# Earlier, split load of the first channel pair's rows, and Toeplitz matmuls of that pair moved into the opening slot

A Trainium2 kernel in raw Bass, reviewed for correctness before it was run.

## The reference

~~~python
import numpy as np
import jax
import jax.numpy as jnp
def _softmax(x, axis=-1):
    return jax.nn.softmax(x, axis=axis)
def _gelu(x):
    return jax.nn.gelu(x, approximate=True)
def _silu(x):
    return jax.nn.silu(x)
def _sigmoid(x):
    return jax.nn.sigmoid(x)
def _layernorm(x, axis=-1, eps=1e-05):
    m = jnp.mean(x, axis=axis, keepdims=True)
    v = jnp.var(x, axis=axis, keepdims=True)
    return (x - m) / jnp.sqrt(v + eps)
def _scatter_add(tgt, idx, src, axis=0):
    return tgt.at[idx].add(src)
def _segment_sum(src, seg, n):
    return jax.ops.segment_sum(src, seg, n)
kernel_name = 'mk_cond_resid_d2_seqx_r2_135c8f'
def setup_inputs(seed: int=0):
    np.random.seed(seed)
    _w = jnp.asarray
    def _rec_inputs():
        import jax
        import jax.numpy as jnp
        _rk = jax.random.key(seed)
        x = -7.109e-05 + 0.9999 * jax.random.normal(jax.random.fold_in(_rk, 1), (64, 128, 2048), jnp.float32)
        _lenS = 128 - jax.random.randint(jax.random.fold_in(_rk, 7), (64,), 0, max(1, 128 // 4) + 1, jnp.int32)
        _lenS2 = 128 - jax.random.randint(jax.random.fold_in(_rk, 8), (64,), 0, max(1, 128 // 4) + 1, jnp.int32)
        itok_B_0_15 = jax.random.randint(jax.random.fold_in(_rk, 11), (64,), 0, 16, jnp.int32)
        itok_B_78_3631 = jax.random.randint(jax.random.fold_in(_rk, 12), (64,), 78, 1816, jnp.int32)
        return (x, itok_B_0_15, itok_B_78_3631)
    x, itok_B_0_15, itok_B_78_3631 = _rec_inputs()
    def _L0_cond_setup():
        import jax, jax.numpy as jnp
        import numpy as np
        B, C, T = (64, 128, 2048)
        S, D = (16, 128)
        key = jax.random.key(seed)
        k1, k2, k3 = jax.random.split(key, 3)
        x = jax.random.normal(k1, (B, C, T), dtype=jnp.float32)
        condition = jax.random.randint(k2, (B,), 0, S, dtype=jnp.int64)
        bound = float(np.sqrt(6.0 / C))
        weights = jax.random.uniform(k3, (S, C, D), dtype=jnp.float32, minval=-bound, maxval=bound)
        return {'x': x, 'condition': condition, 'weights': weights}
    _L0_cond_all = _L0_cond_setup()
    _L0_cond_in = {k: v for k, v in _L0_cond_all.items() if k in ('weights',)}
    del _L0_cond_all
    def _L1_cond_setup():
        import math
        import jax, jax.numpy as jnp
        import numpy as np
        B, H, N, L = (16, 128, 64, 2048)
        DT_MIN, DT_MAX = (0.001, 0.1)
        def _get_kernel(log_dt, C, log_A_real, A_imag, length):
            dt = jnp.exp(log_dt)
            Cc = C[..., 0] + 1j * C[..., 1]
            A = -jnp.exp(log_A_real) + 1j * A_imag
            dtA = A * dt[:, None]
            Ct = Cc * (jnp.exp(dtA) - 1.0) / A
            P = dtA[:, :, None] * jnp.arange(length, dtype=jnp.float32)
            K = 2.0 * jnp.einsum('hn,hnl->hl', Ct, jnp.exp(P)).real
            return K
        key = jax.random.key(seed)
        ks = jax.random.split(key, 5)
        u = jax.random.normal(ks[0], (B, H, L), dtype=jnp.float32)
        log_dt = jax.random.uniform(ks[1], (H,), dtype=jnp.float32) * (math.log(DT_MAX) - math.log(DT_MIN)) + math.log(DT_MIN)
        C = jax.random.normal(ks[2], (H, N, 2), dtype=jnp.float32)
        log_A_real = jnp.log(0.5 * jnp.ones((H, N), dtype=jnp.float32))
        A_imag = math.pi * jnp.broadcast_to(jnp.arange(N, dtype=jnp.float32), (H, N))
        D = jax.random.normal(ks[3], (H,), dtype=jnp.float32)
        length = jax.random.randint(ks[4], (B,), 1, L + 1, dtype=jnp.int32)
        return {'u': u, 'log_dt': log_dt, 'C': C, 'log_A_real': log_A_real, 'A_imag': A_imag, 'D': D, 'length': length}
    _L1_cond_all = _L1_cond_setup()
    _L1_cond_in = {k: v for k, v in _L1_cond_all.items() if k in ('log_dt', 'C', 'log_A_real', 'A_imag', 'D')}
    del _L1_cond_all
    return {'x': x, 'itok_B_0_15': itok_B_0_15, 'itok_B_78_3631': itok_B_78_3631, 'L0_cond_weights': _L0_cond_in['weights'], 'L1_cond_log_dt': _L1_cond_in['log_dt'], 'L1_cond_C': _L1_cond_in['C'], 'L1_cond_log_A_real': _L1_cond_in['log_A_real'], 'L1_cond_A_imag': _L1_cond_in['A_imag'], 'L1_cond_D': _L1_cond_in['D']}
def reference(x, itok_B_0_15, itok_B_78_3631, L0_cond_weights, L1_cond_log_dt, L1_cond_C, L1_cond_log_A_real, L1_cond_A_imag, L1_cond_D):
    import jax
    import jax.numpy as jnp
    def _L0_cond_ref(x, condition, weights):
        import jax, jax.numpy as jnp
        import numpy as np
        B, C, T = (64, 128, 2048)
        S, D = (16, 128)
        W = weights[condition]
        return jnp.einsum('bct,bcd->bdt', x, W)
    def _L1_cond_ref(u, log_dt, C, log_A_real, A_imag, D, length):
        import math
        import jax, jax.numpy as jnp
        import numpy as np
        B, H, N, L = (16, 128, 64, 2048)
        DT_MIN, DT_MAX = (0.001, 0.1)
        def _get_kernel(log_dt, C, log_A_real, A_imag, length):
            dt = jnp.exp(log_dt)
            Cc = C[..., 0] + 1j * C[..., 1]
            A = -jnp.exp(log_A_real) + 1j * A_imag
            dtA = A * dt[:, None]
            Ct = Cc * (jnp.exp(dtA) - 1.0) / A
            P = dtA[:, :, None] * jnp.arange(length, dtype=jnp.float32)
            K = 2.0 * jnp.einsum('hn,hnl->hl', Ct, jnp.exp(P)).real
            return K
        Bq, Hq, Lq = u.shape
        K = _get_kernel(log_dt, C, log_A_real, A_imag, Lq)
        n = 2 * Lq
        kf = jnp.fft.rfft(K, n=n)
        uf = jnp.fft.rfft(u, n=n)
        y = jnp.fft.irfft(uf * kf[None], n=n)[..., :Lq]
        y = y + u * D[:, None]
        mask = (jnp.arange(Lq)[None, :] < length[:, None]).astype(u.dtype)
        return y * mask[:, None, :]
    x = x + _L0_cond_ref(x, itok_B_0_15, L0_cond_weights)
    x = x + _L1_cond_ref(x, L1_cond_log_dt, L1_cond_C, L1_cond_log_A_real, L1_cond_A_imag, L1_cond_D, itok_B_78_3631)
    return x
_drawn_inputs = setup_inputs
def setup_inputs(seed=0):
    import zlib
    import numpy as np
    out = dict(_drawn_inputs(seed))
    spreads = {'L1_cond_log_A_real': (-0.6931471824645996, 0.2)}
    factors = {}
    for name, (base, spread) in spreads.items():
        noise = np.random.default_rng([zlib.crc32(name.encode()), seed]).standard_normal(out[name].shape)
        drawn = base * np.exp(spread * noise) if base else spread * noise
        out[name] = jnp.asarray(drawn.astype(out[name].dtype))
    for name, factor in factors.items():
        out[name] = (out[name] * factor).astype(out[name].dtype)
    return out
~~~

## The kernel before

This version passed the check below.

Parts that the change does not touch are left out, as marked.

~~~python
import math
from contextlib import ExitStack
import concourse.bass as bass
from concourse import mybir
F32 = mybir.dt.float32
F16 = mybir.dt.float16
I32 = mybir.dt.int32
U8 = mybir.dt.uint8
ALU = mybir.AluOpType
ACT = mybir.ActivationFunctionType
P = 128
NB, H, T = 64, 128, 2048
NC = 16
NM = 64
Q = 256
NJ = T // Q
JJ = 2
NG = NJ // JJ
ROWS = JJ * NB
HT = H // 2
NS = 9
US = 8.0
KS = 256.0
ROUND = 1.5 * 2.0 ** 23
TWO_PI_HI = 6.28125
TWO_PI_LO = 2 * math.pi - TWO_PI_HI
LN2_HI = 0.693359375
LN2_LO = math.log(2.0) - LN2_HI
KROW = 3 * P
MUL, ADD, SUB = ALU.mult, ALU.add, ALU.subtract
TAPS = 30
PIECES = 5
BRIDGE = 9
RUNUP = 20
LENGTHS = 8
TURN = 44
WAVES = 5
XS = 6
STAGES = 4
KEPT, HELD, BOTH = 10, 4, 1
KEPT_PLACES = (8, 9, 4, 5, 6, 7, 0, 1, 2, 3)
SPLIT_FROM = NB - KEPT - HELD
HELD_FROM, BOTH_FROM = NB - HELD, NB - BOTH
RING = 6
EARLY = 16
PAIRS = H // 2
UN = 4
PEELED = 3
LOOPS = (PAIRS - 4 - PEELED + 1) // UN
def ap(t, offset, dims, parts=P, first=0):
    width = 1
    for n in t.shape[1:]:
        width *= n
    return bass.AP(t, offset + first * width, [[width, parts]] + [list(d) for d in dims])
def build(nc, x, cond, length, w_in, log_dt, c_in, log_a, a_im, d_in, out):
    u_dram = nc.dram_tensor("u_scratch", [H, ROWS, NG, Q], F32, kind="Internal")
    k_dram = nc.dram_tensor("k_scratch", [H, 2, KROW], F16, kind="Internal")
    ctx = ExitStack()
    with ctx:
        def sb(name, shape, dt, where=ctx):
            return where.enter_context(nc.sbuf_tensor(name, shape, dt))
        def sem(name):
            return ctx.enter_context(nc.semaphore(name))
        cond_sb = sb("cond_sb", [1, NB], I32)
        len_i = sb("len_i", [P, 1], I32)
        len_f = sb("len_f", [P, NG + 1], F32)
        row_i = sb("row_i", [P, 1], I32)
        row_f = sb("row_f", [P, 1], F32)
        pad = sb("pad", [P, 8], F32)
        d_col = sb("d_col", [P, 1], F32)
        act_in = sb("act_in", [P, 1], F32)
        ident = sb("ident", [P, P], F32)
# ... lines 73 to 80 left out
        w_f = sb("w_f", [P, NC, H], F32, mixing)
        x_f = [sb(f"x_f{i}", [P, T], F32, mixing) for i in range(XS - 2)]
        w_buf = [sb(f"w_buf{i}", [P, H], F32, mixing) for i in range(XS)]
        x_f += [sb(f"x_f{i}", [P, T], F32, mixing) for i in range(XS - 2, XS)]
        stage = [sb(f"stage{i}", [P, JJ, NG, Q], F32, mixing) for i in range(STAGES)]
        mixing.close()
        rows = ExitStack()
        u_row = [sb(f"u_row{i}", [P, 2, NG, Q], F32, rows) for i in range(3)]
        u_t = [sb(f"u_t{i}", [P, 2, 2, 2, NG * ROWS], F16, rows) for i in range(2)]
        sb("rows_pad", [P, (XS - 2) * T + (XS + NC) * H - (3 * 2 * NG * Q + 2 * 4 * NG * ROWS)], F32, rows)
        u_row += [sb("u_row3", [P, 2, NG, Q], F32, rows)]
        u_t += [sb("u_t2", [P, 2, 2, 2, NG * ROWS], F16, rows)]
        kept = [sb(f"kept{i}", [P, NG, Q], F32, rows) for i in range(KEPT)]
        rows.close()
        sb("mixing_bytes", [P, XS * T + (XS + NC) * H + KEPT * NG * Q], F32)
        making = ExitStack()
        waves = sb("waves", [P, 2 * NS + 1, H], F32, making)
# ... lines 98 to 107 left out
        tables = ExitStack()
        st_sb = [sb(f"st_sb{i}", [P, 2, 2, NG * ROWS], F16, tables) for i in range(2)]
        g_x = [sb(f"g_x{i}", [P, 2, Q], F32, tables) for i in range(2)]
        g_y = [sb(f"g_y{i}", [P, 2, Q], F32, tables) for i in range(2)]
        g_sb = [sb(f"g_sb{i}", [P, 2, 2, Q], F16, tables) for i in range(4)]
        gt_sb = [sb(f"gt_sb{i}", [P, 2, 2, 2, P], F16, tables) for i in range(2)]
        lam_sb = [sb(f"lam_sb{i}", [P, 2, 2, 2, NM], F16, tables) for i in range(2)]
        toep = [sb(f"toep{i}", [P, 2, 2, Q], F16, tables) for i in range(4)]
        u_t += [sb("u_t3", [P, 2, 2, 2, NG * ROWS], F16, tables)]
        tables.close()
        sb("making_bytes", [P, 9728 + 2 * NG * Q], F32)
# ... lines 119 to 130 left out
        ring_s = ExitStack()
        ring = [sb(f"ring{i}", [P, NG, Q], F32, ring_s) for i in range(RING)]
        ring_s.close()
        outs = ExitStack()
        x_t = [sb("x_t0", [P, 2, 2, NG * ROWS], F16, outs)]
        o_last = sb("o_sb3", [P, NG, Q], F32, outs)
        x_t += [sb("x_t1", [P, 2, 2, NG * ROWS], F16, outs)]
        o_sb = [sb(f"o_sb{i}", [P, NG, Q], F32, outs) for i in range(3)] + [o_last]
        outs.close()
        sb("shaping_bytes", [P, H * 16 + 256 + NS + 1 + 13 * H + 1 + P + 2 * HT * 16], F32)
        bank = ctx.enter_context(nc.psum_tensor("bank", [P, 8, 512], F32))
        s_in = [sem(f"s_in{i}") for i in range(5)]
        s_const, s_tr, s_dve, s_pool = (sem(n) for n in ("s_const", "s_tr", "s_dve", "s_pool"))
        s_turn, s_wave, s_abs = (sem(n) for n in ("s_turn", "s_wave", "s_abs"))
        s_tab, s_msk, s_zero = (sem(n) for n in ("s_tab", "s_msk", "s_zero"))
        s_km, s_kh, s_kl, s_kd = (sem(n) for n in ("s_km", "s_kh", "s_kl", "s_kd"))
        s_x = [sem(f"s_x{i}") for i in range(XS)]
        s_w = sem("s_w")
        s_mm, s_ev = sem("s_mm"), sem("s_ev")
        s_us = [sem(f"s_us{i}") for i in range(STAGES)]
        s_ring = [sem(f"s_ring{i}") for i in range(RING)]
        s_early, s_late, s_last, s_kept = (sem(n) for n in ("s_early", "s_late", "s_last", "s_kept"))
        s_ev_dve = sem("s_ev_dve")
        s_row = [[sem(f"s_row{i}_{h}") for h in range(2)] for i in range(4)]
        s_store = [sem(f"s_store{i}") for i in range(4)]
        s_t = [sem(f"s_t{i}") for i in range(4)]
        s_ut, s_uh, s_ul = (sem(n) for n in ("s_ut", "s_uh", "s_ul"))
        s_gx, s_gs, s_gh, s_g, s_go, s_lam = (
            sem(n) for n in ("s_gx", "s_gs", "s_gh", "s_g", "s_go", "s_lam"))
        s_gt = [sem(f"s_gt{i}") for i in range(2)]
        s_gturn = sem("s_gturn")
        s_st, s_sth, s_stl = (sem(n) for n in ("s_st", "s_sth", "s_stl"))
        s_xt, s_tz = sem("s_xt"), sem("s_tz")
        s_out, s_y, s_ov = (sem(n) for n in ("s_out", "s_y", "s_ov"))
        block = ctx.enter_context(nc.Block())
        class Chain:
            def __init__(self, eng, s):
                self.eng, self.s, self.n = eng, s, 0
            def __call__(self, ins):
                ins.then_inc(self.s, 1)
                self.n += 1
                self.eng.wait_ge(self.s, self.n)
        def slots(eng, body):
            for c in range(PAIRS + 2):
                body(0, c)
        def has(i, c):
            return not isinstance(i, int) or 0 <= c < PAIRS
        def half_buffer(n, j):
            if n < HELD_FROM:
                return kept[KEPT_PLACES[n - SPLIT_FROM]] if j else ring[(n - SPLIT_FROM) % RING]
            if j:
                return ring[(n - SPLIT_FROM) % RING]
            k = n - HELD_FROM
            t = x_f[XS - HELD // 2 + k // 2]
            return ap(t, k % 2 * NG * Q, [[Q, NG], [1, Q]])
        def split_halves(n):
            return [1] if n < HELD_FROM else [0] if n < BOTH_FROM else [0, 1]
        def wait(eng, s, value):
            if not isinstance(value, int) or value > 0:
                eng.wait_ge(s, value)
        def at(j):
            return (j % NG * JJ + j // NG) * NB
        def state(t, part, j):
            return ap(t, part * NG * ROWS + at(j), [[2 * NG * ROWS, 2], [1, NB]])
        def new_state(j):
            return bank[:, 0:2, at(j - 1):at(j - 1) + NB]
        def store_last(eng, j, v):
            eng.wait_ge(s_ov, 4 * PAIRS - 1 + v)
            dst = bass.AP(out.tensor, (H - 1) * T + j * NG * Q + v * 2 * Q, [[H * T, NB], [1, 2 * Q]])
            eng.dma_start(dst, o_sb[3][j * NB:(j + 1) * NB, 2 * v:2 * v + 2, :].rearrange("p g t -> p (g t)"))\
                .then_inc(s_store[3], 16)
        @block.sync
        def _(sp):
            sp.dma_start(cond_sb[:, :], cond.rearrange("(a b) -> a b", a=1)).then_inc(s_in[3], 16)
            sp.dma_start(w_f[:, :, :], w_in.rearrange("s c d -> c s d")).then_inc(s_in[2], 16)
            def load_x(n):
                wait(sp, s_mm, n - XS + 1)
                sp.dma_start(x_f[n % XS][:, :], x[n, :, :]).then_inc(s_x[n % XS], 16)
            def store_u(n, s):
                dst = bass.AP(u_dram, n * NG * Q, [[ROWS * NG * Q, H], [NB * NG * Q, JJ], [1, NG * Q]])
                sp.dma_start(dst, stage[n % STAGES][:, :, :, :].rearrange("p j a t -> p j (a t)")).then_inc(s, 16)
            def store_half(n, j, first, last, s):
                dst = bass.AP(u_dram, (first * ROWS + j * NB + n) * NG * Q, [[ROWS * NG * Q, last - first], [1, NG * Q]])
                sp.dma_start(dst, half_buffer(n, j)[first:last, :, :].rearrange("p a t -> p (a t)")).then_inc(s, 16)
            load_x(0)
            sp.dma_start(nat[0][:, 0:NM], log_a[:, :]).then_inc(s_in[0], 16)
            sp.dma_start(nat[0][:, NM:P], log_a[:, :]).then_inc(s_in[0], 16)
            sp.dma_start(nat[1][:, 0:NM], a_im[:, :]).then_inc(s_in[0], 16)
            sp.dma_start(nat[1][:, NM:P], a_im[:, :]).then_inc(s_in[0], 16)
            sp.dma_start(nat[2][:, 0:P], c_in.rearrange("h n c -> h (n c)")).then_inc(s_in[0], 16)
            sp.dma_start(nat[2][:, P:2 * P], c_in.rearrange("h n c -> h (n c)")).then_inc(s_in[0], 16)
            sp.dma_start(logs[:, 0, :], log_dt.partition_broadcast(P)).then_inc(s_in[1], 16)
            for n in range(1, XS):
                load_x(n)
            for n in range(NB):
                if 1 <= n <= NB - XS:
                    load_x(n + XS - 1)
                if n == LENGTHS:
                    for j in range(JJ):
                        sp.dma_start(len_i[j * NB:(j + 1) * NB, :], length.rearrange("(b a) -> b a", a=1),
                                     allow_slow_non_contiguous=True).then_inc(s_in[4], 16)
                    sp.dma_start(d_col[:, :], d_in.rearrange("(h a) -> h a", a=1)).then_inc(s_in[4], 16)
                sp.wait_ge(s_ev, 2 * (n + 1) if n < NB - 1 else 2 * NB - 1)
                if n < SPLIT_FROM:
                    store_u(n, s_us[n % STAGES])
                    continue
                for j in range(JJ):
                    if j in split_halves(n):
                        if (n, j) == (NB - 1, 1):
                            sp.wait_ge(s_ev_dve, 1)
                        store_half(n, j, 0, EARLY, s_early)
                for j in range(JJ):
                    if j not in split_halves(n):
                        store_half(n, j, 0, H, s_ring[(n - SPLIT_FROM) % RING])
            def load_u(i, c, h):
                wait(sp, s_ov, 4 * (UN * i + c - 4) + 2 * h + 2)
                sp.dma_start(u_row[c % 4][:, h, :, :].rearrange("p g q -> p (g q)"),
                             bass.AP(u_dram, (2 * (UN * i + c) + h) * (ROWS * NG * Q), [[NG * Q, ROWS], [1, NG * Q]]))\
                    .then_inc(s_row[c % 4][h], 16)
            def load_toeplitz(i, c):
                wait(sp, s_out, 4 * (UN * i + c - 3))
                src = bass.AP(k_dram, (UN * i + c) * (4 * KROW), [[1, P], [KROW, 4], [1, Q]])
                sp.dma_start(toep[c % 4][:, :, :, :].rearrange("p h a t -> p (h a) t"), src)\
                    .then_inc(s_t[c % 4], 16)
            def transpose_g(i, c):
                for lo in (0, NM):
                    sp.dma_start(gt_sb[c % 2][:, :, :, :, lo:lo + NM].rearrange("p h a b m -> p (h a b) m"),
                                 g_sb[c % 4][NM - lo:P - lo, :, :, :].rearrange("p h a t -> p (h a t)"),
                                 transpose=True).then_inc(s_gt[c % 2], 16)
            def store_out(i, c, h):
                o = 2 * (c % 2) + h
                if (c, h) == (PAIRS - 1, 1):
                    for v in range(2):
                        store_last(sp, 0, v)
                    return
                sp.wait_ge(s_ov, 4 * (UN * i + c) + 2 * h + 2)
                for j in range(JJ):
                    dst = bass.AP(out.tensor, (2 * (UN * i + c) + h) * T + j * NG * Q, [[H * T, NB], [1, NG * Q]])
                    sp.dma_start(dst, o_sb[o][j * NB:(j + 1) * NB, :, :].rearrange("p g t -> p (g t)"))\
                        .then_inc(s_store[o], 16)
            for r in range(STAGES):
                sp.wait_ge(s_us[r], 16 * len(range(r, SPLIT_FROM, STAGES)))
            for r in range(RING):
                sp.wait_ge(s_ring[r], 16 * len(range(r, BOTH_FROM - SPLIT_FROM, RING)))
            sp.wait_ge(s_early, 16 * (KEPT + HELD + BOTH))
            load_u(0, 0, 0)
            load_u(0, 0, 1)
            sp.wait_ge(s_kd, 80)
            load_toeplitz(0, 0)
            for h in range(2):
                load_u(0, 1, h)
            load_toeplitz(0, 1)
            def slot(i, c):
                if c == 1:
                    sp.wait_ge(s_late, 16 * HELD)
                if c == EARLY // 2 - 2:
                    sp.wait_ge(s_kept, 16 * KEPT)
                if has(i, c + 2) and c > 0:
                    load_u(i, c + 2, 0)
                if has(i, c + 1) and c > 0:
                    wait(sp, s_st, 7 * (UN * i + c) - 6)
                    sp.sem_inc(s_go, 1)
                    sp.wait_ge(s_g, 4 * (UN * i + c + 2))
                    sp.sem_inc(s_go, 1)
                    transpose_g(i, c + 1)
                if has(i, c - 2):
                    store_out(i, c - 2, 1)
                if c == 0:
                    for n in (NB - 2, NB - 1, NB - 4, NB - 3):
                        store_half(n, 0, EARLY, H, s_late)
                    load_u(i, c + 2, 0)
                if has(i, c + 2):
                    load_u(i, c + 2, 1)
                    load_toeplitz(i, c + 2)
                if c == 0:
                    store_half(NB - 1, 1, EARLY, H, s_last)
                elif c < EARLY // 2 - 2:
                    for n in range(SPLIT_FROM + 2 * c - 2, SPLIT_FROM + 2 * c):
                        store_half(n, 1, EARLY, H, s_kept)
                if has(i, c - 1):
                    store_out(i, c - 1, 0)
# ... lines 312 to 315 left out
        def _(pool):
# ... lines 317 to 337 left out
            PORTIONS = [(h, z) for h in range(2) for z in range(2)]
            def outer(i, c):
                r, n = c % 2, UN * i + c
                wait(pool, s_g, 4 * (n - 1))
                for dst, ta, tb in ((g_x, a_re, b_re), (g_y, a_imt, b_imt)):
# ... lines 343 to 352 left out
            def outer_lo(i, c):
                pool.wait_ge(s_gh, UN * i + c + 1)
                for h, z in PORTIONS:
                    part = slice(z * P, (z + 1) * P)
                    pool.tensor_tensor(out=g_sb[c % 4][:, h, 1, part], in0=g_x[c % 2][:, h, part],
                                       in1=g_sb[c % 4][:, h, 0, part], op=SUB).then_inc(s_g, 1)
            def make_lambda(i, c):
                n = UN * i + c
# ... lines 361 to 364 left out
            def weights(n):
                sel = pool.value_load(cond_sb[0:1, n:n + 1], min_val=0, max_val=NC - 1)
                wait(pool, s_mm, n - XS + 1)
                pool.tensor_tensor(out=w_buf[n % XS][:, :], in0=ap(w_f, sel * H, [[1, H]]), in1=ident[:, :], op=ADD)\
                    .then_inc(s_w, 1)
            do2 = Chain(pool, s_pool)
            pool.wait_ge(s_in[2], 16)
            pool.wait_ge(s_in[3], 16)
            for n in range(NB):
                weights(n)
                if n == TAPS:
                    pool.wait_ge(s_tab, 1)
                    for t in st_sb:
                        do2(pool.memset(t[:, :, :, 0:NB], 0.0))
                    pool.sem_inc(s_zero, 1)
                    outer(0, 0)
                    outer(0, 1)
                    make_lambda(0, 0)
                if n == TAPS + PIECES + XS:
                    outer_lo(0, 0)
                    outer_lo(0, 1)
                    for k in range(2):
                        pool.wait_ge(s_kl, 2 * k + 2)
                        for part in range(2):
                            dst = bass.AP(k_dram, (2 * HT * k + part) * KROW + P, [[16, 16], [2 * KROW, HT], [1, 16]])
                            pool.dma_start(dst, k_body[k][:, part, :, :]).then_inc(s_kd, 16)
                    pool.wait_ge(s_kl, PIECES)
                    pool.dma_start(k_dram.ap()[:, :, 0:P], k_head[:, :, :]).then_inc(s_kd, 16)
            def slot(i, c):
                if has(i, c + 2):
# ... lines 395 to 401 left out
        def _(pe):
            pe.wait_ge(s_const, 2)
            for _ in range(RUNUP):
                pe.matmul(bank[:, 0, 0:P], ident[:, :], ident[:, :], start=True, stop=True)
            def taps(piece, b):
                if piece == 0:
                    pe.wait_ge(s_tab, 1)
                if piece < PIECES - 1:
                    for h in range(32):
                        last = pe.matmul(bank[0:16, b, h * 16:(h + 1) * 16], k_lhs[:, 32 * piece + h, :],
                                         b_re[:, 32 * piece + h, :], start=True, stop=True)
                else:
                    last = pe.matmul(bank[:, b, 0:1], c_top[:, :], b_re[:, 0, 0:1], start=True, stop=True)
                last.then_inc(s_km, 1)
            def turned(piece, b):
                c, h = piece // 2, piece % 2
                pe.wait_ge(s_g, 4 * (c + 1))
                for a in range(2):
                    for tb in range(2):
                        k = 2 * a + tb
                        last = pe.matmul(bank[:, b, k * P:(k + 1) * P], g_sb[c][:, h, a, tb * P:(tb + 1) * P],
                                         swap[:, :, :].rearrange("p a m -> p (a m)"), start=True, stop=True)
                last.then_inc(s_gturn, 1)
            for n in range(NB):
                wait(pe, s_ev, 2 * (n - 1))
                if n == 1:
                    pe.wait_ge(s_in[0], 96)
                    srcs = [nat[0][:, 0:P], nat[1][:, 0:P],
                            ap(nat[2], 0, [[P, 2], [2, NM]]), ap(nat[2], 1, [[P, 2], [2, NM]])]
                    for k, src in enumerate(srcs):
                        last = pe.transpose(bank[:, 4 + k, 0:P], src, ident[:, :])
                    last.then_inc(s_tr, 1)
                    pe.wait_ge(s_dve, 4)
                piece = n - TAPS
                if 0 <= piece < PIECES:
                    taps(piece, 4 * (n % 2))
                turn = n - TURN
                if 0 <= turn < 4:
                    turned(turn, 4 * (n % 2))
                pe.wait_ge(s_x[n % XS], 16 * (n // XS + 1))
                pe.wait_ge(s_w, n + 1)
                for k in (1, 2, 3, 0):
                    if k == 0 and 0 <= piece < PIECES:
                        pe.wait_ge(s_kl, piece + 1)
                    if k == 0 and 0 <= turn < 4:
                        pe.wait_ge(s_gt[turn // 2], 16 * (turn % 2 + 1))
                    last = pe.matmul(bank[:, 4 * (n % 2) + k, :], w_buf[n % XS][:, :],
                                     x_f[n % XS][:, k * 512:(k + 1) * 512], start=True, stop=True)
                last.then_inc(s_mm, 1)
            def transpose_u(i, c, k):
                q, g, n = k // NG, k % NG, UN * i + c
                if k % 8 == 0:
                    pe.wait_ge(s_row[c % 4][k // 8], 16 * (i + c // 4 + 1))
                if g == 0:
                    wait(pe, s_ul, 4 * n + q - 3)
                h, tb = q // 2, q % 2
                last = pe.transpose(bank[:, 4 + q, g * P:(g + 1) * P],
                                    u_row[c % 4][:, h, g, tb * P:(tb + 1) * P], ident[:, :])
                if g == NG - 1:
                    last.then_inc(s_ut, 1)
            SPLIT = ((0, 0), (1, 0), (0, 1))
            def inputs_to_state(i, c):
                n = UN * i + c
                pe.wait_ge(s_gt[c % 2], 32 * (UN // 2 * i + c // 2 + 1))
                pe.wait_ge(s_ul, 4 * n + 4)
                wait(pe, s_stl, 7 * n)
                for h in range(2):
                    for m, (tb, (a, b)) in enumerate((tb, ab) for tb in range(2) for ab in SPLIT):
                        last = pe.matmul(bank[:, h, 0:(NJ - 1) * NB], gt_sb[c % 2][:, h, a, 1 - tb, :],
                                         u_t[c % 4][:, h, tb, b, 0:(NJ - 1) * NB],
                                         start=(m == 0), stop=(m == 5))
                last.then_inc(s_st, 1)
            def advance(i, c, j):
                n = UN * i + c
                pe.wait_ge(s_lam, 4 * n + 4)
                pe.wait_ge(s_sth, 7 * n + j)
                pe.wait_ge(s_stl, 7 * n + j)
                for h in range(2):
                    for m, (a, b) in enumerate(SPLIT):
                        last = pe.matmul(bank[:, h, at(j):at(j) + NB],
                                         lam_sb[c % 2][:, h, a, :, :].rearrange("p k m -> p (k m)"),
                                         st_sb[c % 2][:, h, b, at(j):at(j) + NB], start=False, stop=(m == 2),
                                         skip_group_check=True)
                last.then_inc(s_st, 1)
            def out_part(i, c, k, between):
                h, gr, n = k // NG, k % NG, UN * i + c
                u, g, t, st = u_t[c % 4], g_sb[c % 4], toep[c % 4], st_sb[c % 2]
                y, col, rows_ = 2 + (k // 2) % 2, (gr % 2) * Q, slice(gr * ROWS, (gr + 1) * ROWS)
                if k == 0:
                    pe.wait_ge(s_tz, n + 1)
                    pe.wait_ge(s_xt, 2 * n + 2)
                if k % 2 == 0:
                    wait(pe, s_y, 4 * n + k // 2 - 1)
                if h == 0:
                    pe.wait_ge(s_sth, 7 * n + NG + gr)
                    pe.wait_ge(s_stl, 7 * n + NG + gr)
                first = True
                for tb in range(2):
                    for a in range(2):
                        for b in range(2 - a):
                            pe.matmul(bank[:, y, col + tb * P + NM:col + Q], u[:, h, tb, a, rows_],
                                      t[:, h, b, NM:Q - tb * P], start=first, stop=False, skip_group_check=True)
                            if first:
                                between(2 * k)
                            first = False
                    for b in range(2):
                        pe.matmul(bank[:, y, col + tb * P:col + tb * P + NM], x_t[c % 2][:, h, tb, rows_],
                                  t[:, h, b, 0:NM], start=False, stop=False, skip_group_check=True)
                for m, (a, b) in enumerate(SPLIT):
                    last = pe.matmul(bank[:, y, col:col + Q], st[:, h, a, gr * ROWS:(gr + 1) * ROWS],
                                     g[:, h, b, :], start=False, stop=(m == 2), skip_group_check=True)
                    if m == 0:
                        between(2 * k + 1)
                if k % 2 == 1:
                    last.then_inc(s_out, 1)
            def work(columns):
                pe.matmul(bank[:, 3, 0:columns], ident[:, :], ap(a_re, 0, [[1, columns]]), start=True, stop=True)
            pe.wait_ge(s_ev, 2 * (NB - 1))
            for _ in range(BRIDGE):
                work(512)
            pe.wait_ge(s_ev, 2 * NB - 1)
            pe.wait_ge(s_ev_dve, 1)
            for k in range(16):
                transpose_u(0, 0, k)
                if k % NG == NG - 1:
                    work(P)
            pe.wait_ge(s_zero, 1)
            def slot(i, c):
                now, before, after = has(i, c), has(i, c - 1), has(i, c + 1)
                def between(k):
                    if after:
                        transpose_u(i, c + 1, k)
                if c == 0:
                    inputs_to_state(i, c)
                    for k in range(8):
                        if 1 <= k <= 6:
                            work(P)
                            work(P)
                            advance(i, c, k)
                        for m in (2 * k - 2, 2 * k - 1) if 1 <= k <= 6 else range(12, 16) if k == 7 else ():
                            between(m)
                    return
                for k in range(8):
                    if k == 2 and now:
                        inputs_to_state(i, c)
                    if before:
                        out_part(i, c - 1, k, between)
                    if now and k >= 2:
                        advance(i, c, k - 1)
            slots(pe, slot)
        @block.scalar
        def _(act):
            act.wait_ge(s_const, 2)
            act.activation(act_in[:, :], ident[:, 0:1], ACT.Copy)
            def waves_of_turns():
                act.wait_ge(s_turn, 1)
                act.activation(waves[:, 0:NS, :], turns, ACT.Sin, scale=6.283185)
                act.activation(waves[:, 2 * NS, :], waves[:, NS, :], ACT.Sin, scale=3.1415925).then_inc(s_abs, 1)
                act.wait_ge(s_abs, 1)
# ... lines 561 to 569 left out
            def g_hi(i, c):
                n = UN * i + c
                act.wait_ge(s_gs, 4 * n + 4)
                wait(act, s_out, 4 * (n - 4))
                act.activation(g_sb[c % 4][:, :, 0, :], g_x[c % 2][:, :, :], ACT.Copy).then_inc(s_gh, 1)
            act.wait_ge(s_const, 12)
            for n in range(NB):
# ... lines 577 to 583 left out
                act.wait_ge(s_mm, n + 1)
                q = n - SPLIT_FROM
                if q < 0:
                    wait(act, s_us[n % STAGES], 16 * (n // STAGES))
                elif q == 0:
                    act.wait_ge(s_kd, 80)
                for j in range(JJ):
                    if q < 0:
                        to = stage[n % STAGES][:, j, :, :]
                    else:
                        to = half_buffer(n, j)
                        if n < HELD_FROM and j == 1 and KEPT_PLACES[q] < 2 * STAGES:
                            r = KEPT_PLACES[q] // 2
                            act.wait_ge(s_us[r], 16 * len(range(r, SPLIT_FROM, STAGES)))
                        if (n, j) == (NB - 1, 1):
                            continue
                        if n >= HELD_FROM or j == 0:
                            if j == (n >= HELD_FROM):
                                wait(act, s_ring[q % RING], 16 * (q // RING))
                    half = bank[:, 4 * (n % 2) + 2 * j:4 * (n % 2) + 2 * j + 2, :]
                    act.activation(to.rearrange("p a (b t) -> p (a b) t", t=P),
                                   half.rearrange("p a (b t) -> p (a b) t", t=P)[:, :, ::-1], ACT.Copy)\
                        .then_inc(s_ev, 1)
                if n == WAVES:
                    waves_of_turns()
# ... lines 609 to 611 left out
            def u_hi(i, c, q):
                n = UN * i + c
                act.wait_ge(s_ut, 4 * n + q + 1)
                if q == 0:
                    wait(act, s_out, 4 * (n - 3))
                act.activation(u_t[c % 4][:, q // 2, q % 2, 0, :], bank[:, 4 + q, :], ACT.Copy, scale=US)\
                    .then_inc(s_uh, 1)
            def fold_toeplitz(i, c):
# ... lines 620 to 623 left out
            def state_hi(i, c, j):
                n = UN * i + c
                act.wait_ge(s_st, 7 * n + j)
                if j == 1:
                    wait(act, s_out, 4 * (n - 1))
                act.activation(state(st_sb[c % 2], 0, j), new_state(j), ACT.Copy).then_inc(s_sth, 1)
            def out_evac(i, c, v):
                n = UN * i + c
                o = 2 * (c % 2) + v // 2
                act.wait_ge(s_out, 4 * n + v + 1)
                if v % 2 == 0 and (c >= 2 or not isinstance(i, int)):
                    act.wait_ge(s_store[o], 32 * (UN // 2 * i + c // 2))
                act.activation(o_sb[o][:, 2 * (v % 2):2 * (v % 2) + 2, :].rearrange("p g t -> p (g t)"),
                               bank[:, 2 + v % 2, :], ACT.Copy, scale=1.0 / (US * KS)).then_inc(s_y, 1)
# ... lines 638 to 641 left out
            def slot(i, c):
# ... lines 643 to 646 left out
                for what, of, k in steps if c else first:
                    if (c, what, of, k) == (1, "u", 2, 0):
                        act.wait_ge(s_late, 16 * HELD)
                    if (c, what, of, k) == (2, "o", 1, 2):
                        act.wait_ge(s_last, 16)
# ... lines 652 to 666 left out
        def _(dve):
            do = Chain(dve, s_dve)
            def ts(o, a, s1, s2, op0, op1=None):
                do(dve.tensor_scalar(o, a, s1, s2, op0, op1) if op1 else dve.tensor_scalar(o, a, s1, None, op0))
            def tt(o, a, b, op):
# ... lines 672 to 694 left out
            for k, t in enumerate((ai, cr, ci)):
                do(dve.tensor_copy(t[:, :], bank[:, 5 + k, 0:P]))
            dve.wait_ge(s_in[1], 16)
            exponential(exps[:, :, :], logs[:, :, :], *(t[:, :, :] for t in ex), ex_i[:, :, :])
            dt, om, cy, f = exps[:, 0, :], omega[:, :], cycles[:, :], freq[:, :]
# ... lines 700 to 823 left out
            dve.sem_inc(s_tab, 1)
            dve.wait_ge(s_in[4], 16 * (JJ + 1))
            do(dve.tensor_copy(len_f[:, NG:NG + 1], len_i[:, :]))
            ts(d_col[:, :], d_col[:, :], KS, KS, MUL, ADD)
# ... lines 828 to 847 left out
            dve.wait_ge(s_mm, NB)
            dve.wait_ge(s_ring[(NB - 1 - SPLIT_FROM) % RING], 16 * ((NB - 1 - SPLIT_FROM) // RING))
            dve.tensor_copy(half_buffer(NB - 1, 1).rearrange("p a (b t) -> p (a b) t", t=P),
                            bank[:, 6:8, :].rearrange("p a (b t) -> p (a b) t", t=P)[:, :, ::-1]).then_inc(s_ev_dve, 1)
            def u_lo(i, c, q):
                dve.wait_ge(s_uh, 4 * (UN * i + c) + q + 1)
                t = u_t[c % 4]
                dve.scalar_tensor_tensor(out=t[:, q // 2, q % 2, 1, :], in0=bank[:, 4 + q, :], scalar=US,
                                         in1=t[:, q // 2, q % 2, 0, :], op0=MUL, op1=SUB).then_inc(s_ul, 1)
            def state_lo(i, c, j):
                dve.wait_ge(s_sth, 7 * (UN * i + c) + j)
                dve.tensor_tensor(out=state(st_sb[c % 2], 1, j), in0=new_state(j),
                                  in1=state(st_sb[c % 2], 0, j), op=SUB).then_inc(s_stl, 1)
            def first_half(i, c, part):
                n = UN * i + c
                if part == 0:
                    dve.wait_ge(s_ul, 4 * n + 4)
                    wait(dve, s_out, 4 * (n - 1))
                to = slice(NM, P) if part == 0 else slice(0, NM)
                dve.tensor_copy(x_t[c % 2][to, :, :, :].rearrange("p h b r -> p (h b) r"),
                                u_t[c % 4][NM:P, :, :, part, :].rearrange("p h b r -> p (h b) r")).then_inc(s_xt, 1)
            def overlay(i, c, v):
                dve.wait_ge(s_y, 4 * (UN * i + c) + v + 1)
                at = 4 * (c % 2) + v
                dve.memset(pad[0:1, at:at + 1], 0.0)
# ... lines 873 to 896 left out
_INS = ["x", "itok_B_0_15", "itok_B_78_3631", "L0_cond_weights", "L1_cond_log_dt", "L1_cond_C",
        "L1_cond_log_A_real", "L1_cond_A_imag", "L1_cond_D"]
def kernel(**inputs):
# ... lines 900 to 905 left out
    for name in _INS:
        a = _np.ascontiguousarray(inputs[name])
        arrays[f"in_{name}"] = a
        args.append(nc.dram_tensor(f"in_{name}", a.shape, _mybir.dt.from_np(a.dtype), kind="ExternalInput").ap())
    shape = arrays["in_x"].shape
    args.append(nc.dram_tensor("out_0", shape, _mybir.dt.float32, kind="ExternalOutput").ap())
# ... lines 912 to 915 left out
~~~

## The change

The change shortens the hand-over from the mixing phase to the convolution phase. Rows of the first pair for samples 0 to 59 are fetched from DRAM while the last samples are still being mixed, and the last four samples' rows go straight from their SBUF half buffers into `u_row[0]`. `out_part` is split into `taps_part` and `states_part`, so that the first pair's Toeplitz products replace dummy matmuls while the state recurrence waits. `inputs_to_state` starts its first channel as soon as that channel's operands are ready, and fewer bridging matmuls are issued.

~~~diff
--- before.py
+++ after.py
@@ -29,9 +29,9 @@
 KROW = 3 * P
 MUL, ADD, SUB = ALU.mult, ALU.add, ALU.subtract
 TAPS = 30
 PIECES = 5
-BRIDGE = 9
+BRIDGE = 4
 RUNUP = 20
 LENGTHS = 8
 TURN = 44
 WAVES = 5
@@ -149,9 +149,9 @@
         s_mm, s_ev = sem("s_mm"), sem("s_ev")
         s_us = [sem(f"s_us{i}") for i in range(STAGES)]
         s_ring = [sem(f"s_ring{i}") for i in range(RING)]
         s_early, s_late, s_last, s_kept = (sem(n) for n in ("s_early", "s_late", "s_last", "s_kept"))
-        s_ev_dve = sem("s_ev_dve")
+        s_ev_dve, s_near, s_tail = (sem(n) for n in ("s_ev_dve", "s_near", "s_tail"))
         s_row = [[sem(f"s_row{i}_{h}") for h in range(2)] for i in range(4)]
         s_store = [sem(f"s_store{i}") for i in range(4)]
         s_t = [sem(f"s_t{i}") for i in range(4)]
         s_ut, s_uh, s_ul = (sem(n) for n in ("s_ut", "s_uh", "s_ul"))
@@ -221,28 +221,8 @@
             sp.dma_start(nat[2][:, P:2 * P], c_in.rearrange("h n c -> h (n c)")).then_inc(s_in[0], 16)
             sp.dma_start(logs[:, 0, :], log_dt.partition_broadcast(P)).then_inc(s_in[1], 16)
             for n in range(1, XS):
                 load_x(n)
-            for n in range(NB):
-                if 1 <= n <= NB - XS:
-                    load_x(n + XS - 1)
-                if n == LENGTHS:
-                    for j in range(JJ):
-                        sp.dma_start(len_i[j * NB:(j + 1) * NB, :], length.rearrange("(b a) -> b a", a=1),
-                                     allow_slow_non_contiguous=True).then_inc(s_in[4], 16)
-                    sp.dma_start(d_col[:, :], d_in.rearrange("(h a) -> h a", a=1)).then_inc(s_in[4], 16)
-                sp.wait_ge(s_ev, 2 * (n + 1) if n < NB - 1 else 2 * NB - 1)
-                if n < SPLIT_FROM:
-                    store_u(n, s_us[n % STAGES])
-                    continue
-                for j in range(JJ):
-                    if j in split_halves(n):
-                        if (n, j) == (NB - 1, 1):
-                            sp.wait_ge(s_ev_dve, 1)
-                        store_half(n, j, 0, EARLY, s_early)
-                for j in range(JJ):
-                    if j not in split_halves(n):
-                        store_half(n, j, 0, H, s_ring[(n - SPLIT_FROM) % RING])
             def load_u(i, c, h):
                 wait(sp, s_ov, 4 * (UN * i + c - 4) + 2 * h + 2)
                 sp.dma_start(u_row[c % 4][:, h, :, :].rearrange("p g q -> p (g q)"),
                              bass.AP(u_dram, (2 * (UN * i + c) + h) * (ROWS * NG * Q), [[NG * Q, ROWS], [1, NG * Q]]))\
@@ -267,17 +247,55 @@
                 for j in range(JJ):
                     dst = bass.AP(out.tensor, (2 * (UN * i + c) + h) * T + j * NG * Q, [[H * T, NB], [1, NG * Q]])
                     sp.dma_start(dst, o_sb[o][j * NB:(j + 1) * NB, :, :].rearrange("p g t -> p (g t)"))\
                         .then_inc(s_store[o], 16)
-            for r in range(STAGES):
-                sp.wait_ge(s_us[r], 16 * len(range(r, SPLIT_FROM, STAGES)))
+            def first_rows():
+                sp.wait_ge(s_w, NB)
+                for r in range(STAGES):
+                    sp.wait_ge(s_us[r], 16 * len(range(r, SPLIT_FROM, STAGES)))
+                for r in range(RING):
+                    sp.wait_ge(s_ring[r], 16 * len(range(r, HELD_FROM - SPLIT_FROM, RING)))
+                sp.wait_ge(s_early, 16 * KEPT)
+                for h in range(2):
+                    for j in range(JJ):
+                        sp.dma_start(u_row[0][j * NB:j * NB + HELD_FROM, h, :, :].rearrange("p g q -> p (g q)"),
+                                     bass.AP(u_dram, (h * ROWS + j * NB) * NG * Q, [[NG * Q, HELD_FROM], [1, NG * Q]]))\
+                            .then_inc(s_row[0][h], 16)
+                sp.wait_ge(s_kd, 80)
+                load_toeplitz(0, 0)
+            def near_rows(n, j):
+                sp.dma_start(u_row[0][j * NB + n:j * NB + n + 1, :, :, :].rearrange("p h g q -> p h (g q)"),
+                             half_buffer(n, j)[0:2, :, :].rearrange("p g q -> p (g q)")).then_inc(s_tail, 16)
+            for n in range(NB):
+                if 1 <= n <= NB - XS:
+                    load_x(n + XS - 1)
+                if n == LENGTHS:
+                    for j in range(JJ):
+                        sp.dma_start(len_i[j * NB:(j + 1) * NB, :], length.rearrange("(b a) -> b a", a=1),
+                                     allow_slow_non_contiguous=True).then_inc(s_in[4], 16)
+                    sp.dma_start(d_col[:, :], d_in.rearrange("(h a) -> h a", a=1)).then_inc(s_in[4], 16)
+                if n == HELD_FROM + 1:
+                    first_rows()
+                sp.wait_ge(s_ev, 2 * (n + 1) if n < NB - 1 else 2 * NB - 1)
+                if n == NB - 1:
+                    near_rows(n, 0)
+                    sp.wait_ge(s_ev_dve, 1)
+                    near_rows(n, 1)
+                if n < SPLIT_FROM:
+                    store_u(n, s_us[n % STAGES])
+                    continue
+                for j in range(JJ):
+                    if j in split_halves(n):
+                        store_half(n, j, 0, EARLY, s_early if n < HELD_FROM else s_near)
+                for j in range(JJ):
+                    if j not in split_halves(n):
+                        store_half(n, j, 0, H, s_ring[(n - SPLIT_FROM) % RING])
+                if HELD_FROM <= n < NB - 1:
+                    for j in range(JJ):
+                        near_rows(n, j)
             for r in range(RING):
                 sp.wait_ge(s_ring[r], 16 * len(range(r, BOTH_FROM - SPLIT_FROM, RING)))
-            sp.wait_ge(s_early, 16 * (KEPT + HELD + BOTH))
-            load_u(0, 0, 0)
-            load_u(0, 0, 1)
-            sp.wait_ge(s_kd, 80)
-            load_toeplitz(0, 0)
+            sp.wait_ge(s_near, 16 * (HELD + BOTH))
             for h in range(2):
                 load_u(0, 1, h)
             load_toeplitz(0, 1)
             def slot(i, c):
@@ -450,9 +468,11 @@
                 last.then_inc(s_mm, 1)
             def transpose_u(i, c, k):
                 q, g, n = k // NG, k % NG, UN * i + c
                 if k % 8 == 0:
-                    pe.wait_ge(s_row[c % 4][k // 8], 16 * (i + c // 4 + 1))
+                    pe.wait_ge(s_row[c % 4][k // 8], 16 * (i + c // 4 + 1 + (c % 4 == 0)))
+                    if (c, k) == (0, 0):
+                        pe.wait_ge(s_tail, 16 * JJ * HELD)
                 if g == 0:
                     wait(pe, s_ul, 4 * n + q - 3)
                 h, tb = q // 2, q % 2
                 last = pe.transpose(bank[:, 4 + q, g * P:(g + 1) * P],
@@ -462,11 +482,11 @@
             SPLIT = ((0, 0), (1, 0), (0, 1))
             def inputs_to_state(i, c):
                 n = UN * i + c
                 pe.wait_ge(s_gt[c % 2], 32 * (UN // 2 * i + c // 2 + 1))
-                pe.wait_ge(s_ul, 4 * n + 4)
                 wait(pe, s_stl, 7 * n)
                 for h in range(2):
+                    pe.wait_ge(s_ul, 4 * n + 2 * h + 2)
                     for m, (tb, (a, b)) in enumerate((tb, ab) for tb in range(2) for ab in SPLIT):
                         last = pe.matmul(bank[:, h, 0:(NJ - 1) * NB], gt_sb[c % 2][:, h, a, 1 - tb, :],
                                          u_t[c % 4][:, h, tb, b, 0:(NJ - 1) * NB],
                                          start=(m == 0), stop=(m == 5))
@@ -482,20 +502,17 @@
                                          lam_sb[c % 2][:, h, a, :, :].rearrange("p k m -> p (k m)"),
                                          st_sb[c % 2][:, h, b, at(j):at(j) + NB], start=False, stop=(m == 2),
                                          skip_group_check=True)
                 last.then_inc(s_st, 1)
-            def out_part(i, c, k, between):
+            def taps_part(i, c, k, between):
                 h, gr, n = k // NG, k % NG, UN * i + c
-                u, g, t, st = u_t[c % 4], g_sb[c % 4], toep[c % 4], st_sb[c % 2]
+                u, t = u_t[c % 4], toep[c % 4]
                 y, col, rows_ = 2 + (k // 2) % 2, (gr % 2) * Q, slice(gr * ROWS, (gr + 1) * ROWS)
                 if k == 0:
                     pe.wait_ge(s_tz, n + 1)
                     pe.wait_ge(s_xt, 2 * n + 2)
                 if k % 2 == 0:
                     wait(pe, s_y, 4 * n + k // 2 - 1)
-                if h == 0:
-                    pe.wait_ge(s_sth, 7 * n + NG + gr)
-                    pe.wait_ge(s_stl, 7 * n + NG + gr)
                 first = True
                 for tb in range(2):
                     for a in range(2):
                         for b in range(2 - a):
@@ -506,15 +523,29 @@
                             first = False
                     for b in range(2):
                         pe.matmul(bank[:, y, col + tb * P:col + tb * P + NM], x_t[c % 2][:, h, tb, rows_],
                                   t[:, h, b, 0:NM], start=False, stop=False, skip_group_check=True)
+            def states_part(i, c, k, between):
+                h, gr, n = k // NG, k % NG, UN * i + c
+                g, st = g_sb[c % 4], st_sb[c % 2]
+                y, col = 2 + (k // 2) % 2, (gr % 2) * Q
                 for m, (a, b) in enumerate(SPLIT):
                     last = pe.matmul(bank[:, y, col:col + Q], st[:, h, a, gr * ROWS:(gr + 1) * ROWS],
                                      g[:, h, b, :], start=False, stop=(m == 2), skip_group_check=True)
                     if m == 0:
                         between(2 * k + 1)
                 if k % 2 == 1:
                     last.then_inc(s_out, 1)
+            def out_part(i, c, k, between):
+                h, gr, n = k // NG, k % NG, UN * i + c
+                if h == 0:
+                    pe.wait_ge(s_sth, 7 * n + NG + gr)
+                    pe.wait_ge(s_stl, 7 * n + NG + gr)
+                if c > 0 or k >= NG:
+                    taps_part(i, c, k, between)
+                else:
+                    between(2 * k)
+                states_part(i, c, k, between)
             def work(columns):
                 pe.matmul(bank[:, 3, 0:columns], ident[:, :], ap(a_re, 0, [[1, columns]]), start=True, stop=True)
             pe.wait_ge(s_ev, 2 * (NB - 1))
             for _ in range(BRIDGE):
@@ -534,10 +565,13 @@
                 if c == 0:
                     inputs_to_state(i, c)
                     for k in range(8):
                         if 1 <= k <= 6:
-                            work(P)
-                            work(P)
+                            if k <= NG:
+                                taps_part(i, c, k - 1, lambda m: None)
+                            else:
+                                work(P)
+                                work(P)
                             advance(i, c, k)
                         for m in (2 * k - 2, 2 * k - 1) if 1 <= k <= 6 else range(12, 16) if k == 7 else ():
                             between(m)
                     return
~~~

## The check

The check is the build for the chip, then a run in the instruction-level simulator with its race detector on. The run must end, and the outputs must be finite and agree with the reference within bounds. The ways it can end:

A. it passes
B. a data race: two accesses to the same memory (SBUF, PSUM or DRAM) that nothing orders, a PSUM bank conflict among them
C. a semaphore race: a wait that different increments can meet, or an increment or clear that is not ordered with a wait and can change what the wait sees
D. deadlock or hang: instructions wait on each other for ever, whether the build finds the cycle, the simulator stops, or the run times out
E. NaN or inf turns up in an output or on the way
F. wrong values: finite, but they differ from the reference by more than the check allows
G. a read of memory that was never written or still holds another tile's data, or an access out of bounds
H. the build refuses the kernel: no space, an operand or instruction that the hardware rules do not allow, or a check of the builder such as low-precision accumulation
I. the chip stops the program with an error

## The review, before the run

**Overlay of `u_row[0]` (least trusted).** By the allocation order, `u_row[0]` takes floats 0..2047 of the region, exactly where `w_f` lies.
- Pool reads `w_f` on all 128 partitions in every `weights(n)`, up to n=63.
- `first_rows` guards this with `sp.wait_ge(s_w, NB)`, but it runs at the top of trip `n == HELD_FROM + 1`, which is 61.
- `near_rows(60, 0)` and `near_rows(60, 1)` are issued at the end of trip 60. They overwrite partitions 60 and 124 of `w_f`.
- By then SP has only waited for `s_ev >= 122`. That leads through ACT to `s_mm >= 61`, and through PE to `s_w >= 61`, so only `weights(0..60)` are ordered.
- `weights(61..63)` wait only for `s_mm` 56 to 58. They will normally have run already, but no semaphore says so. This is an unordered Pool read against a DMA write.

**`ring[0]` and `x_t[0]`.** These share bytes.
- `store_half(62, 1, 0, H, s_ring[0])` reads `ring[0]`. DVE's `first_half(0, 0, ..)` writes `x_t[0]`.
- Before the change, PE's `s_row` wait came from a load issued after SP's final `s_ring` waits. Now it comes from `first_rows`, which waits for `s_ring[0] >= 32` only; sample 62 needs 48.
- `s_tail` counts only the `near_rows` copies. No visible wait orders that store before the write.

**`x_f[4]` and `u_row[3]`.** These share floats 11008..13055.
- `near_rows(60, 0)` and `near_rows(61, 0)` read there. `load_u(0, 3, ..)` writes there in SP slot 1 after waiting for `s_late`.
- SP never waits for `s_tail`, so only queue order separates them. The Trainium skill's DMA page says DMAs on one queue are not ordered by that alone.

**PSUM values.** Slot 0 now leaves four groups open in banks 2 and 3.
- `taps_part` k=0 uses bank 2, columns 0..255. k=1 then issues `start=first` in the same bank. By the skill's PSUM page this clears the written bits of the whole 2 KiB bank.
- `states_part(0,0,0)` with `start=False` therefore overwrites the k=0 taps instead of adding to them. k=3 does the same to k=2 in bank 3.
- At k=5 and 6, `work(P)` writes `bank[:, 3, 0:columns]` with `start=True`. That destroys k=2's first 128 columns and clears k=3's bits.
- Channel 0 loses its taps in three of four groups. If the run reaches the comparison, the values are wrong.

**Deadlock.** `taps_part(0,0,0)` now waits for `s_tz >= 1` and `s_xt >= 2` before `advance(0,0,1)`. This is safe only if ACT and DVE do the fold and `first_half` before their second state step. Their slot order is not shown, so some risk remains.

**Counts checked.**
- `s_row[0][h]` gets 2×16, and the first wait is 32. For c=4 the wait is 48 = 32+16. The other slots are unchanged.
- `s_tail`: 4 samples × 2 halves × 16 = 128, equal to `16 * JJ * HELD`.
- `s_early`: 10×16 = 160. `s_near`: (3+2)×16 = 80. Both match.
- `s_ring` in `first_rows`: 32, 32, 32, 32, 16, 16 for samples 50..59. Ring 4's second store follows ACT's wait on the first, so the count of 16 is unambiguous.
- `s_kd >= 80` was already met before sample 50 was evacuated.

**Safe.**
- DRAM rows 0..59 of channels 0 and 1 are all covered by `s_us`, `s_ring` and `s_early`.
- The partition ranges 0..59, 64..123 and the eight near rows together fill `u_row[0]`, so nothing is read unwritten.
- The `s_ul` wait of `4n+2h+2` matches `q // 2`.
- `x_f[5]`/`u_t[2]` and the `o_sb` overlays are reached only after PE's `s_tail` wait.
- `BRIDGE` affects only warm-up.

**Build.** `near_rows` pairs a `[1, 2, 1024]` destination with a `[2, 1024]` source. The element counts are equal, so only a strict shape check would refuse it.

The race detector should object during the run, before outputs are compared.

A 3%, B 62%, C 3%, D 6%, E 1%, F 19%, G 1%, H 4%, I 1%.
Forecast: B

## The result

The version failed with a data race.

~~~text
RaceCondition: Single-core race (core 0)
WRITE(u_row0) without proper synchronization with prior op READ(w_f) which is Pool instruction #132, but this WRITE is only synchronized with Pool instructions through #131. The current op is SDMA packets on HWDGE queue of SP (qSPDynamicHW) engines 0,1 (#148 on engine 0).
Prior Instruction I-2667 :  PL TensorTensor out=[dt.float32@w_buf1_set:[[128, 128], [1, 128]]] in=[dt.float32@w_f_set:R[Pool_tmp_2672][[2048, 128], [1, 128]], dt.float32@ident_set:[[128, 128], [1, 128]]] op=AluOpType.add  update:S[s_w]++1
Current Instruction I-319 :  SP DMACopy out=[dt.float32@u_row0_set+122880:[[2048, 1], [1024, 2], [1, 1024]]] in=[dt.float32@x_f4_set:[[2048, 2], [1, 1], [1, 1024]]] queue=qSPDynamicHW mode=Copy oob_is_err=True cce_op=AluOpType.bypass single_packet=False ant_dge_precooked=False  update:S[s_tail]+=16
~~~

## The repair

A later version passed the same check. Against the failing version:

~~~diff
--- before.py
+++ after.py
@@ -243,19 +243,18 @@
                     for v in range(2):
                         store_last(sp, 0, v)
                     return
                 sp.wait_ge(s_ov, 4 * (UN * i + c) + 2 * h + 2)
                 for j in range(JJ):
                     dst = bass.AP(out.tensor, (2 * (UN * i + c) + h) * T + j * NG * Q, [[H * T, NB], [1, NG * Q]])
                     sp.dma_start(dst, o_sb[o][j * NB:(j + 1) * NB, :, :].rearrange("p g t -> p (g t)"))\
                         .then_inc(s_store[o], 16)
             def first_rows():
-                sp.wait_ge(s_w, NB)
                 for r in range(STAGES):
                     sp.wait_ge(s_us[r], 16 * len(range(r, SPLIT_FROM, STAGES)))
                 for r in range(RING):
                     sp.wait_ge(s_ring[r], 16 * len(range(r, HELD_FROM - SPLIT_FROM, RING)))
                 sp.wait_ge(s_early, 16 * KEPT)
                 for h in range(2):
                     for j in range(JJ):
                         sp.dma_start(u_row[0][j * NB:j * NB + HELD_FROM, h, :, :].rearrange("p g q -> p (g q)"),
                                      bass.AP(u_dram, (h * ROWS + j * NB) * NG * Q, [[NG * Q, HELD_FROM], [1, NG * Q]]))\
@@ -267,18 +266,20 @@
                              half_buffer(n, j)[0:2, :, :].rearrange("p g q -> p (g q)")).then_inc(s_tail, 16)
             for n in range(NB):
                 if 1 <= n <= NB - XS:
                     load_x(n + XS - 1)
                 if n == LENGTHS:
                     for j in range(JJ):
                         sp.dma_start(len_i[j * NB:(j + 1) * NB, :], length.rearrange("(b a) -> b a", a=1),
                                      allow_slow_non_contiguous=True).then_inc(s_in[4], 16)
                     sp.dma_start(d_col[:, :], d_in.rearrange("(h a) -> h a", a=1)).then_inc(s_in[4], 16)
+                if n == HELD_FROM:
+                    sp.wait_ge(s_w, NB)
                 if n == HELD_FROM + 1:
                     first_rows()
                 sp.wait_ge(s_ev, 2 * (n + 1) if n < NB - 1 else 2 * NB - 1)
                 if n == NB - 1:
                     near_rows(n, 0)
                     sp.wait_ge(s_ev_dve, 1)
                     near_rows(n, 1)
                 if n < SPLIT_FROM:
                     store_u(n, s_us[n % STAGES])
@@ -889,18 +890,20 @@
                 dve.scalar_tensor_tensor(out=t[:, q // 2, q % 2, 1, :], in0=bank[:, 4 + q, :], scalar=US,
                                          in1=t[:, q // 2, q % 2, 0, :], op0=MUL, op1=SUB).then_inc(s_ul, 1)
             def state_lo(i, c, j):
                 dve.wait_ge(s_sth, 7 * (UN * i + c) + j)
                 dve.tensor_tensor(out=state(st_sb[c % 2], 1, j), in0=new_state(j),
                                   in1=state(st_sb[c % 2], 0, j), op=SUB).then_inc(s_stl, 1)
             def first_half(i, c, part):
                 n = UN * i + c
                 if part == 0:
+                    if n == 0:
+                        dve.wait_ge(s_ring[0], 16 * len(range(0, BOTH_FROM - SPLIT_FROM, RING)))
                     dve.wait_ge(s_ul, 4 * n + 4)
                     wait(dve, s_out, 4 * (n - 1))
                 to = slice(NM, P) if part == 0 else slice(0, NM)
                 dve.tensor_copy(x_t[c % 2][to, :, :, :].rearrange("p h b r -> p (h b) r"),
                                 u_t[c % 4][NM:P, :, :, part, :].rearrange("p h b r -> p (h b) r")).then_inc(s_xt, 1)
             def overlay(i, c, v):
                 dve.wait_ge(s_y, 4 * (UN * i + c) + v + 1)
                 at = 4 * (c % 2) + v
                 dve.memset(pad[0:1, at:at + 1], 0.0)
~~~

## Which parts matter

Each of these was run through the same check:

- only the part of the repair at lines 252 to 252 (from `sp.wait_ge(s_w, NB)`) of the failing version: failed with a data race, as before
- only the part of the repair at lines 276 to 276 (from `if n == HELD_FROM + 1:`) of the failing version: failed with a data race ("RaceCondition: Single-core race (core 0) / WRITE(x_t0) without proper synchronization with prior op READ(ring0) that updates s_ring0 to 48, but this WRITE only waited on s_ring0 >= 32. The prior op is SDMA packets on HWDGE queue of SP (qSPDynamicHW) engines 0,1,2,3,4,5,6,7,8,9,10,11,12,13,14,15 (#160 on engine 0). / Prior Instruction I-347 :  SP DMACopy out=[dt.float32@u_scratch_set+129024:[[131072, 128], [1, 1024]]] in=[dt.float32@ring0_set:[[1024, 128], [1, 1024]]] queue=qSPDynamicHW mode=Copy oob_is_err=True cce_op=AluOpType.bypass single_packet=False")
- only the part of the repair at lines 898 to 898 (from `dve.wait_ge(s_ul, 4 * n + 4)`) of the failing version: failed with a data race, as before
- the repair without its part at lines 252 to 252 (from `sp.wait_ge(s_w, NB)`) of the failing version: passed the check
- the repair without its part at lines 276 to 276 (from `if n == HELD_FROM + 1:`) of the failing version: failed with a data race, as before
- the repair without its part at lines 898 to 898 (from `dve.wait_ge(s_ul, 4 * n + 4)`) of the failing version: failed with a data race ("RaceCondition: Single-core race (core 0) / WRITE(x_t0) without proper synchronization with prior op READ(ring0) that updates s_ring0 to 48, but this WRITE only waited on s_ring0 >= 32. The prior op is SDMA packets on HWDGE queue of SP (qSPDynamicHW) engines 0,1,2,3,4,5,6,7,8,9,10,11,12,13,14,15 (#160 on engine 0). / Prior Instruction I-346 :  SP DMACopy out=[dt.float32@u_scratch_set+129024:[[131072, 128], [1, 1024]]] in=[dt.float32@ring0_set:[[1024, 128], [1, 1024]]] queue=qSPDynamicHW mode=Copy oob_is_err=True cce_op=AluOpType.bypass single_packet=False")

## Why

**The fault.** `u_row[0]` and `w_f` share bytes. The version guards that overlay with `sp.wait_ge(s_w, NB)` inside `first_rows()`, which runs at `if n == HELD_FROM + 1:`, so at the top of SP's trip 61. The first write into `u_row[0]` comes earlier: `if HELD_FROM <= n < NB - 1:` already calls `near_rows(n, j)` at the end of trip 60.

The message fits that trip.
- The destination offset is 122880 = 60 × 2048, which is partition 60. The source is `x_f4` at offset 0, and `half_buffer(60, 0)` gives exactly that. The write is `near_rows(60, 0)`.
- The Pool read writes `w_buf1`, and 61 % 6 = 1. Of the reads not yet ordered (61 to 63), only `weights(61)` uses that buffer.

In trip 60 SP has waited for `s_ev >= 122`. ACT reaches that value after `s_mm >= 61`, and PE reaches that after `s_w >= 61`. So `weights(0..60)` are ordered before the DMA. `weights(61)` itself waits only for `s_mm >= 56`, and nothing makes the DMA wait for it. The tool says the same: ordered through #131, not #132.

The older version loaded `u_row[0]` only after the loop. There `s_ev >= 127` implies `s_mm >= 64` and `s_w >= 64`, so it needed no explicit wait.

**A second fault of the same kind.** With only the line 276 part applied, the run fails on `x_t0` against `ring0`. The source DMA writes `u_scratch` at 129024 = 126 × 1024, which is n = 62, j = 1: `store_half(62, 1, 0, H, s_ring[0])`. It is the third store on `s_ring[0]`, after samples 50 and 56, so it ends at 48. The new path to DVE's `first_half(0, 0, ..)` carries `s_ring[0]` only to 32, the value of the wait in `first_rows`, `16 * len(range(0, 10, 6))` = 32. The old path went through the final `s_ring` waits, because the load of `u_row[0]` was issued after them.

**The repair.**
- Line 276: `if n == HELD_FROM:` with `sp.wait_ge(s_w, NB)` makes SP wait for all 64 weight additions before any `near_rows`. This is a real cure. It cannot block: `weights(63)` needs `s_mm >= 58`, and SP has already seen `s_ev >= 120`, hence `s_mm >= 60`.
- Line 898: DVE waits for `s_ring[0]` at `16 * len(range(0, 13, 6))` = 48 before it first writes `x_t[0]`. This too is a real cure, because the full count means the store has finished.
- Line 252: removing the old wait is tidying. The repair without this part passed.

The runs decide. The line 276 and 898 parts together pass. Without 276 the first race stays; without 898 the second appears.

**Not settled.** The repair leaves `taps_part`, `states_part` and the `work(P)` calls of slot 0 as they were. By the code, k=1 starts in bank 2 while k=0's group is open, and `work(P)` writes bank 3, columns 0..127, where k=2's partial sums lie. The repaired version still passed. Whether the bounds, which are not printed, tolerate an error confined to channel 0, or the reading misses something, no run above shows.

## On a chip

It can do harm: if Pool lags, `weights(61)` to `weights(63)` read rows of partitions 60 and 124 that already hold `u` data, and a late store of `ring[0]` would send `x_t[0]` bytes to DRAM, with wrong values in either case and nothing in the kernel to report them. This rests on the code and on the Trainium skill's page "Trainium Architecture — The Big Picture", which calls unsynchronised concurrent access to the same memory a real hazard. How often Pool or the store would be late enough is not shown.

## The review in hindsight

The review chose the right letter and named the very DMA and read that the tool reported. The deciding step was to place the guard in trip 61 and the first write in trip 60, then follow `s_ev >= 122` back through `s_mm` to `s_w >= 61`. It also found the `ring[0]`/`x_t[0]` race with the right values, 32 against 48, which two partial runs confirmed.

Of its other claims, one stays open and one did not hold.
- "If the run reaches the comparison, the values are wrong." The repaired version leaves those PSUM lines alone and passed. That shows only that the check was met, with bounds the review had not seen. It does not refute the reading of the PSUM lines: by the written-bits rule that the review cites, a chip would lose those sums of channel 0, so the pass is no reason to copy these lines.
- For `x_f[4]` and `u_row[3]` it said "so only queue order separates them". The repair adds no `s_tail` wait and passed. SP waits for `s_late` at 64, the full count of four stores queued after those copies. Each store covers 112 partitions and so should use all 16 SDMA engines, and a DMA's semaphore increment lands only after every earlier write from the same engine. The two copies had therefore finished.

Its doubt about a deadlock in slot 0 was not borne out: the repaired version kept that wait order and ran to the end.

## What to carry to other kernels

When loads into a shared buffer are split and moved earlier, find the earliest new write in the issuing order and check that the guard stands before that one, not before the largest load. Work out the semaphore value that guard guarantees and compare it with the last reader of the bytes. Then look at what the old, later load ordered by implication for other engines: a wait that has been passed over, such as 32 where 48 used to hold, can open a second race far from the changed lines.
